# Phase D tail: prefetching all eight blocks of routed-expert results into the spent expert-weight buffers, and reordering the combine steps on VectorE

A Trainium2 kernel in raw Bass, reviewed for correctness before it was run.

## The reference

~~~python
import numpy as np
import jax
import jax.numpy as jnp
def _softmax(x, axis=-1):
    return jax.nn.softmax(x, axis=axis)
def _gelu(x):
    return jax.nn.gelu(x, approximate=True)
def _silu(x):
    return jax.nn.silu(x)
def _sigmoid(x):
    return jax.nn.sigmoid(x)
def _layernorm(x, axis=-1, eps=1e-05):
    m = jnp.mean(x, axis=axis, keepdims=True)
    v = jnp.var(x, axis=axis, keepdims=True)
    return (x - m) / jnp.sqrt(v + eps)
def _scatter_add(tgt, idx, src, axis=0):
    return tgt.at[idx].add(src)
def _segment_sum(src, seg, n):
    return jax.ops.segment_sum(src, seg, n)
kernel_name = 'mk_flamingo_gated_d2_seqx_r4_841d1a'
def setup_inputs(seed: int=0):
    np.random.seed(seed)
    _w = jnp.asarray
    def _rec_inputs():
        import jax
        import jax.numpy as jnp
        _rk = jax.random.key(seed)
        x = -0.0002928 + 1 * jax.random.normal(jax.random.fold_in(_rk, 1), (16, 256, 256), jnp.float32)
        _lenS = 256 - jax.random.randint(jax.random.fold_in(_rk, 7), (16,), 0, max(1, 256 // 4) + 1, jnp.int32)
        _lenS2 = 77 - jax.random.randint(jax.random.fold_in(_rk, 8), (16,), 0, max(1, 77 // 4) + 1, jnp.int32)
        _ctx_1024P = jax.random.normal(jax.random.fold_in(_rk, 11), (16, 16, 256), jnp.float32)
        _ctx_1024c = jax.random.dirichlet(jax.random.fold_in(_rk, 511), 0.3 * jnp.ones((16,), jnp.float32), (16, 77))
        _ctx_1024t = jnp.einsum('bsk,bkd->bsd', _ctx_1024c, _ctx_1024P)
        _ctx_1024t = _ctx_1024t * jax.lax.rsqrt(jnp.mean(jnp.square(_ctx_1024t)) + 1e-12) * 0.953939
        ctx_1024 = -1.39393e-06 + 0.999914 * (_ctx_1024t + 0.3 * jax.random.normal(jax.random.fold_in(_rk, 611), (16, 77, 256), jnp.float32))
        _g = jax.random.normal(jax.random.fold_in(_rk, 9001), (2, 2), jnp.float32)
        _g = jnp.sign(_g) * jnp.maximum(jnp.abs(_g), 1.0) + (_g == 0) * 1.0
        g_xattn = _g[0]
        g_ffn = _g[1]
        return (x, ctx_1024, g_xattn, g_ffn)
    x, ctx_1024, g_xattn, g_ffn = _rec_inputs()
    def _L0_xattn_setup():
        import jax, jax.numpy as jnp
        import numpy as np
        import math
        NUM_HEADS = 16
        key = jax.random.key(seed)
        ks = jax.random.split(key, 9)
        B, S, D = (2, 512, 256)
        hd = D // NUM_HEADS
        s_in = 1.0 / math.sqrt(D)
        return {'q': jax.random.normal(ks[0], (B, S, D), jnp.float32), 'k': jax.random.normal(ks[1], (B, S, D), jnp.float32), 'v': jax.random.normal(ks[2], (B, S, D), jnp.float32), 'Wq': jax.random.normal(ks[3], (D, D), jnp.float32) * s_in, 'bq': jnp.zeros((D,), jnp.float32), 'Wk': jax.random.normal(ks[4], (D, hd), jnp.float32) * s_in, 'bk': jnp.zeros((hd,), jnp.float32), 'Wv': jax.random.normal(ks[5], (D, hd), jnp.float32) * s_in, 'bv': jnp.zeros((hd,), jnp.float32)}
    _L0_xattn_all = _L0_xattn_setup()
    _L0_xattn_in = {k: v for k, v in _L0_xattn_all.items() if k in ('Wq', 'bq', 'Wk', 'bk', 'Wv', 'bv')}
    del _L0_xattn_all
    def _L0_ffn_setup():
        import jax, jax.numpy as jnp
        import numpy as np
        LN_EPS = 1e-05
        NORM_EPS = 1e-12
        def _layernorm(x, gamma, beta):
            mu = x.mean(axis=-1, keepdims=True)
            var = ((x - mu) ** 2).mean(axis=-1, keepdims=True)
            return (x - mu) * jax.lax.rsqrt(var + LN_EPS) * gamma + beta
        def _l2norm(x, axis):
            n = jnp.sqrt((x ** 2).sum(axis=axis, keepdims=True))
            return x / jnp.maximum(n, NORM_EPS)
        key = jax.random.key(seed)
        ks = jax.random.split(key, 4)
        B, N, D, E, S, H = (64, 64, 256, 16, 16, 64)
        x = jax.random.normal(ks[0], (B, N, D), dtype=jnp.float32)
        mu = jax.random.normal(ks[1], (D, E, S), dtype=jnp.float32) / np.sqrt(D)
        w1 = jax.random.normal(ks[2], (E, D, H), dtype=jnp.float32) * np.sqrt(2.0 / D)
        w2 = jax.random.normal(ks[3], (E, H, D), dtype=jnp.float32) * np.sqrt(2.0 / (H + D))
        return {'x': x, 'ln_gamma': jnp.ones((D,), jnp.float32), 'ln_beta': jnp.zeros((D,), jnp.float32), 'mu': mu, 'scale': jnp.ones((1,), jnp.float32), 'w1': w1, 'b1': jnp.zeros((E, H), jnp.float32), 'w2': w2, 'b2': jnp.zeros((E, D), jnp.float32)}
    _L0_ffn_all = _L0_ffn_setup()
    _L0_ffn_in = {k: v for k, v in _L0_ffn_all.items() if k in ('ln_gamma', 'ln_beta', 'mu', 'scale', 'w1', 'b1', 'w2', 'b2')}
    del _L0_ffn_all
    def _L1_xattn_setup():
        import jax, jax.numpy as jnp
        import numpy as np
        B, S, D, DFF = (4, 512, 256, 1024)
        EPS = 1e-05
        def layernorm(x, gamma, beta):
            mu = jnp.mean(x, axis=-1, keepdims=True)
            var = jnp.var(x, axis=-1, keepdims=True)
            return (x - mu) * jax.lax.rsqrt(var + EPS) * gamma + beta
        def attention(Q, K, V, causal):
            d_k = Q.shape[-1]
            scores = jnp.einsum('bqd,bkd->bqk', Q, K) / jnp.sqrt(jnp.asarray(d_k, Q.dtype))
            if causal:
                q_len, k_len = (scores.shape[-2], scores.shape[-1])
                mask = jnp.tril(jnp.ones((q_len, k_len), dtype=bool))
                scores = jnp.where(mask[None], scores, jnp.asarray(-jnp.inf, scores.dtype))
            w = jax.nn.softmax(scores, axis=-1)
            return jnp.einsum('bqk,bkd->bqd', w, V)
        key = jax.random.key(seed)
        ks = jax.random.split(key, 12)
        sd = 0.02
        return {'y': jax.random.normal(ks[0], (B, S, D), jnp.float32), 'Z': jax.random.normal(ks[1], (B, S, D), jnp.float32), 'w1': jax.random.normal(ks[2], (D, DFF), jnp.float32) * sd, 'b1': jnp.zeros((DFF,), jnp.float32), 'w2': jax.random.normal(ks[3], (DFF, D), jnp.float32) * sd, 'b2': jnp.zeros((D,), jnp.float32), 'g1': jnp.ones((D,), jnp.float32), 'beta1': jnp.zeros((D,), jnp.float32), 'g2': jnp.ones((D,), jnp.float32), 'beta2': jnp.zeros((D,), jnp.float32), 'g3': jnp.ones((D,), jnp.float32), 'beta3': jnp.zeros((D,), jnp.float32)}
    _L1_xattn_all = _L1_xattn_setup()
    _L1_xattn_in = {k: v for k, v in _L1_xattn_all.items() if k in ('w1', 'b1', 'w2', 'b2', 'g1', 'beta1', 'g2', 'beta2', 'g3', 'beta3')}
    del _L1_xattn_all
    def _L1_ffn_setup():
        import jax, jax.numpy as jnp
        import numpy as np
        D = 256
        H = 192
        E = 8
        K = 2
        NS = 2
        ROUTE_SCALE = 1.0
        def _gated_mlp(x, w1, w2):
            h = x @ w1.T
            y, g = jnp.split(h, 2, axis=-1)
            return y * jax.nn.silu(g) @ w2.T
        key = jax.random.key(seed)
        ks = jax.random.split(key, 6)
        s = 0.02
        return {'x': jax.random.normal(ks[0], (2, 256, D), jnp.float32), 'gate_w': jax.random.normal(ks[1], (E, D), jnp.float32) * s, 'W1': jax.random.normal(ks[2], (E, 2 * H, D), jnp.float32) * s, 'W2': jax.random.normal(ks[3], (E, D, H), jnp.float32) * s, 'Ws1': jax.random.normal(ks[4], (2 * NS * H, D), jnp.float32) * s, 'Ws2': jax.random.normal(ks[5], (D, NS * H), jnp.float32) * s}
    _L1_ffn_all = _L1_ffn_setup()
    _L1_ffn_in = {k: v for k, v in _L1_ffn_all.items() if k in ('gate_w', 'W1', 'W2', 'Ws1', 'Ws2')}
    del _L1_ffn_all
    return {'x': x, 'ctx_1024': ctx_1024, 'g_xattn': g_xattn, 'g_ffn': g_ffn, 'L0_xattn_Wq': _L0_xattn_in['Wq'], 'L0_xattn_bq': _L0_xattn_in['bq'], 'L0_xattn_Wk': _L0_xattn_in['Wk'], 'L0_xattn_bk': _L0_xattn_in['bk'], 'L0_xattn_Wv': _L0_xattn_in['Wv'], 'L0_xattn_bv': _L0_xattn_in['bv'], 'L0_ffn_ln_gamma': _L0_ffn_in['ln_gamma'], 'L0_ffn_ln_beta': _L0_ffn_in['ln_beta'], 'L0_ffn_mu': _L0_ffn_in['mu'], 'L0_ffn_scale': _L0_ffn_in['scale'], 'L0_ffn_w1': _L0_ffn_in['w1'], 'L0_ffn_b1': _L0_ffn_in['b1'], 'L0_ffn_w2': _L0_ffn_in['w2'], 'L0_ffn_b2': _L0_ffn_in['b2'], 'L1_xattn_w1': _L1_xattn_in['w1'], 'L1_xattn_b1': _L1_xattn_in['b1'], 'L1_xattn_w2': _L1_xattn_in['w2'], 'L1_xattn_b2': _L1_xattn_in['b2'], 'L1_xattn_g1': _L1_xattn_in['g1'], 'L1_xattn_beta1': _L1_xattn_in['beta1'], 'L1_xattn_g2': _L1_xattn_in['g2'], 'L1_xattn_beta2': _L1_xattn_in['beta2'], 'L1_xattn_g3': _L1_xattn_in['g3'], 'L1_xattn_beta3': _L1_xattn_in['beta3'], 'L1_ffn_gate_w': _L1_ffn_in['gate_w'], 'L1_ffn_W1': _L1_ffn_in['W1'], 'L1_ffn_W2': _L1_ffn_in['W2'], 'L1_ffn_Ws1': _L1_ffn_in['Ws1'], 'L1_ffn_Ws2': _L1_ffn_in['Ws2']}
def reference(x, ctx_1024, g_xattn, g_ffn, L0_xattn_Wq, L0_xattn_bq, L0_xattn_Wk, L0_xattn_bk, L0_xattn_Wv, L0_xattn_bv, L0_ffn_ln_gamma, L0_ffn_ln_beta, L0_ffn_mu, L0_ffn_scale, L0_ffn_w1, L0_ffn_b1, L0_ffn_w2, L0_ffn_b2, L1_xattn_w1, L1_xattn_b1, L1_xattn_w2, L1_xattn_b2, L1_xattn_g1, L1_xattn_beta1, L1_xattn_g2, L1_xattn_beta2, L1_xattn_g3, L1_xattn_beta3, L1_ffn_gate_w, L1_ffn_W1, L1_ffn_W2, L1_ffn_Ws1, L1_ffn_Ws2):
    import jax
    import jax.numpy as jnp
    def _L0_xattn_ref(q, k, v, Wq, bq, Wk, bk, Wv, bv):
        import jax, jax.numpy as jnp
        import numpy as np
        import math
        NUM_HEADS = 16
        B, S, D = q.shape
        H = NUM_HEADS
        hd = D // H
        qp = (q @ Wq + bq).reshape(B, H, S, hd)
        kp = k @ Wk + bk
        vp = v @ Wv + bv
        scale = 1.0 / math.sqrt(D)
        att = jnp.einsum('bhsd,btd->bhst', qp, kp) * scale
        att = jax.nn.softmax(att, axis=-1)
        out = jnp.einsum('bhst,btd->bhsd', att, vp)
        out = out.transpose(0, 2, 1, 3).reshape(B, S, D)
        return out
    def _L0_ffn_ref(x, ln_gamma, ln_beta, mu, scale, w1, b1, w2, b2):
        import jax, jax.numpy as jnp
        import numpy as np
        LN_EPS = 1e-05
        NORM_EPS = 1e-12
        def _layernorm(x, gamma, beta):
            mu = x.mean(axis=-1, keepdims=True)
            var = ((x - mu) ** 2).mean(axis=-1, keepdims=True)
            return (x - mu) * jax.lax.rsqrt(var + LN_EPS) * gamma + beta
        def _l2norm(x, axis):
            n = jnp.sqrt((x ** 2).sum(axis=axis, keepdims=True))
            return x / jnp.maximum(n, NORM_EPS)
        B, N, D = x.shape
        _, E, S = mu.shape
        xn = _layernorm(x, ln_gamma, ln_beta)
        x_unit = _l2norm(xn, axis=-1)
        mu_unit = _l2norm(mu, axis=0)
        logits = jnp.einsum('bnd,des->bnes', x_unit * scale, mu_unit)
        dispatch = jax.nn.softmax(logits, axis=1)
        combine = jax.nn.softmax(logits.reshape(B, N, E * S), axis=-1).reshape(B, N, E, S)
        slot_in = jnp.einsum('bnd,bnes->besd', xn, dispatch)
        h = jax.nn.gelu(jnp.einsum('besd,edh->besh', slot_in, w1) + b1[None, :, None, :], approximate=False)
        slot_out = jnp.einsum('besh,ehd->besd', h, w2) + b2[None, :, None, :]
        out = jnp.einsum('besd,bnes->bnd', slot_out, combine)
        return out
    def _L1_xattn_ref(y, Z, w1, b1, w2, b2, g1, beta1, g2, beta2, g3, beta3):
        import jax, jax.numpy as jnp
        import numpy as np
        B, S, D, DFF = (4, 512, 256, 1024)
        EPS = 1e-05
        def layernorm(x, gamma, beta):
            mu = jnp.mean(x, axis=-1, keepdims=True)
            var = jnp.var(x, axis=-1, keepdims=True)
            return (x - mu) * jax.lax.rsqrt(var + EPS) * gamma + beta
        def attention(Q, K, V, causal):
            d_k = Q.shape[-1]
            scores = jnp.einsum('bqd,bkd->bqk', Q, K) / jnp.sqrt(jnp.asarray(d_k, Q.dtype))
            if causal:
                q_len, k_len = (scores.shape[-2], scores.shape[-1])
                mask = jnp.tril(jnp.ones((q_len, k_len), dtype=bool))
                scores = jnp.where(mask[None], scores, jnp.asarray(-jnp.inf, scores.dtype))
            w = jax.nn.softmax(scores, axis=-1)
            return jnp.einsum('bqk,bkd->bqd', w, V)
        sa = attention(y, y, y, causal=True)
        y = layernorm(y + sa, g1, beta1)
        ca = attention(y, Z, Z, causal=False)
        y = layernorm(y + ca, g2, beta2)
        h = jax.nn.relu(jnp.einsum('bsd,df->bsf', y, w1) + b1)
        ff = jnp.einsum('bsf,fd->bsd', h, w2) + b2
        y = layernorm(y + ff, g3, beta3)
        return y
    def _L1_ffn_ref(x, gate_w, W1, W2, Ws1, Ws2):
        import jax, jax.numpy as jnp
        import numpy as np
        D = 256
        H = 192
        E = 8
        K = 2
        NS = 2
        ROUTE_SCALE = 1.0
        def _gated_mlp(x, w1, w2):
            h = x @ w1.T
            y, g = jnp.split(h, 2, axis=-1)
            return y * jax.nn.silu(g) @ w2.T
        x_shape = x.shape
        xf = x.reshape(-1, D)
        T = xf.shape[0]
        scores = jax.nn.softmax((xf @ gate_w.T).astype(jnp.float32), axis=-1)
        top_vals, top_idx = jax.lax.top_k(scores, K)
        weights = (top_vals * ROUTE_SCALE).astype(x.dtype)
        w_dense = jnp.zeros((T, E), x.dtype).at[jnp.arange(T)[:, None], top_idx].set(weights)
        h = jnp.einsum('td,ehd->teh', xf, W1)
        y, g = jnp.split(h, 2, axis=-1)
        eo = jnp.einsum('teh,edh->ted', y * jax.nn.silu(g), W2)
        z = jnp.einsum('te,ted->td', w_dense, eo)
        z = z + _gated_mlp(xf, Ws1, Ws2)
        return z.reshape(x_shape)
    x = x + jnp.tanh(g_xattn[0]) * _L0_xattn_ref(_layernorm(x, axis=-1), ctx_1024, ctx_1024, L0_xattn_Wq, L0_xattn_bq, L0_xattn_Wk, L0_xattn_bk, L0_xattn_Wv, L0_xattn_bv)
    x = x + jnp.tanh(g_ffn[0]) * _L0_ffn_ref(_layernorm(x, axis=-1), L0_ffn_ln_gamma, L0_ffn_ln_beta, L0_ffn_mu, L0_ffn_scale, L0_ffn_w1, L0_ffn_b1, L0_ffn_w2, L0_ffn_b2)
    x = x + jnp.tanh(g_xattn[1]) * _L1_xattn_ref(_layernorm(x, axis=-1), ctx_1024, L1_xattn_w1, L1_xattn_b1, L1_xattn_w2, L1_xattn_b2, L1_xattn_g1, L1_xattn_beta1, L1_xattn_g2, L1_xattn_beta2, L1_xattn_g3, L1_xattn_beta3)
    x = x + jnp.tanh(g_ffn[1]) * _L1_ffn_ref(_layernorm(x, axis=-1), L1_ffn_gate_w, L1_ffn_W1, L1_ffn_W2, L1_ffn_Ws1, L1_ffn_Ws2)
    return x
_drawn_inputs = setup_inputs
def setup_inputs(seed=0):
    import zlib
    import numpy as np
    out = dict(_drawn_inputs(seed))
    spreads = {'g_ffn': (-1.0, 0.6),
     'L0_xattn_bq': (0.0, 0.8),
     'L0_xattn_bk': (0.0, 2.0),
     'L0_xattn_bv': (0.0, 0.1),
     'L0_ffn_ln_gamma': (1.0, 0.6),
     'L0_ffn_ln_beta': (0.0, 0.8),
     'L0_ffn_b1': (0.0, 0.8),
     'L0_ffn_b2': (0.0, 0.655),
     'L1_xattn_b1': (0.0, 0.1),
     'L1_xattn_b2': (0.0, 0.1),
     'L1_xattn_g1': (1.0, 0.2),
     'L1_xattn_beta1': (0.0, 0.1),
     'L1_xattn_g2': (1.0, 0.2),
     'L1_xattn_beta2': (0.0, 0.1),
     'L1_xattn_g3': (1.0, 0.2),
     'L1_xattn_beta3': (0.0, 0.1)}
    factors = {'L0_ffn_mu': 45.222,
     'L1_ffn_gate_w': 8.0,
     'L1_ffn_W1': 8.0,
     'L1_ffn_W2': 8.0,
     'L1_ffn_Ws1': 8.0,
     'L1_ffn_Ws2': 8.0}
    for name, (base, spread) in spreads.items():
        noise = np.random.default_rng([zlib.crc32(name.encode()), seed]).standard_normal(out[name].shape)
        drawn = base * np.exp(spread * noise) if base else spread * noise
        out[name] = jnp.asarray(drawn.astype(out[name].dtype))
    for name, factor in factors.items():
        out[name] = (out[name] * factor).astype(out[name].dtype)
    return out
~~~

## The kernel before

This version passed the check below.

Parts that the change does not touch are left out, as marked.

~~~python
from contextlib import ExitStack
import concourse.bass as bass
from concourse import mybir
F32 = mybir.dt.float32
F32R = mybir.dt.float32r
F16 = mybir.dt.float16
BF16 = mybir.dt.bfloat16
U32 = mybir.dt.uint32
ALU = mybir.AluOpType
ACT = mybir.ActivationFunctionType
AX = mybir.AxisListType
P = 128
NB, S, D = 16, 256, 256
TT = S // P
KD = D // P
L = 77
G, HD = 16, 16
UG = 8
NE0, NS0, H0 = 16, 16, 64
SLOTS = NE0 * NS0
FF = 1024
FC = FF // P
NE1, H1 = 8, 192
SH = 384
SC = SH // P
CW = 2 * D + D
XW = 2 * 2 * H1 + 2 * D
TB = 512
NBLK = NB * S // TB
BT = TB // P
NT = NB * S // P
TOKENS = NB * S
XT = 2 * NT + NE1 - 1
ROW = D + 2
ROWS = NE1 * TOKENS + 14 * P
FILL = ROWS // P // (NB - 1)
LN_EPS = 1e-5
# ... lines 38 to 82 left out
class Kernel:
# ... lines 84 to 86 left out
    def sb(self, ctx, name, shape, dt=F32):
        return ctx.enter_context(self.nc.sbuf_tensor(name, shape, dt))
    def ps(self, ctx, name, shape, dt=F32):
        return ctx.enter_context(self.nc.psum_tensor(name, shape, dt))
    def sig(self, ctx, name, per=1, step=1):
        sem = ctx.enter_context(self.nc.semaphore(name))
# ... lines 93 to 103 left out
    def build(self):
        nc = self.nc
        self.sorted_rows = nc.dram_tensor("sorted_rows", [ROWS, ROW], F32, kind="Internal").ap()
        self.expert_out = nc.dram_tensor("expert_out", [2 * TOKENS, D], F32, kind="Internal").ap()
        with ExitStack() as whole:
# ... lines 109 to 111 left out
            self.minus_half = self.sb(whole, "minus_half", [P, 4])
            self.early = self.sb(whole, "early_weights", [P, NE0 * D])
            with ExitStack() as moe:
                self.CT = self.sb(moe, "combineT_all", [P, NB, TT, S])
# ... lines 116 to 118 left out
                self.b2 = self.sb(moe, "e_b2", [P, KD, NE0])
                half = self.early.shape[1] // 2
                self.w1 = self.early[:, 0:half].rearrange("p (k q h) -> p k q h", k=KD, h=P)
                self.w2 = self.early[:, half:2 * half].rearrange("p (q d) -> p q d", d=D)
                with ExitStack() as c:
                    self.phase_a(c)
# ... lines 125 to 139 left out
    def stage_shared(self, n):
        return self.early[:, n * CW:(n + 1) * CW]
    def stage_expert(self, e):
        first = 0 if e % 2 else SC * CW
        return self.early[:, first:first + XW]
    def phase_a(self, c):
        nc, ins = self.nc, self.ins
# ... lines 147 to 234 left out
        PRE, MID, OUT, MIX = range(4)
        def unit_steps(u):
            return [(MID, "scores_out", u), (MID, "exps", u), (MID, "high_part", u), (MID, "low_part", u)]
        order = [(MID, "scores", 0), (OUT, "turn_p", 3), (MID, "row_max", 0), (OUT, "probT_act", 3),
# ... lines 239 to 242 left out
                 (PRE, "ln1_apply"), (MIX, "neg_maxT"), (MID, "exps", 1), (OUT, "values", 3), (OUT, "out_sum", 2),
                 (MIX, "combine"), (OUT, "out_sum", 3), (MID, "high_part", 1), (MIX, "turn_comb"), (MIX, "dispatch"),
                 (MID, "scores", 2), (OUT, "out_rec"), (MIX, "normalise"), (MIX, "combineT_out"), (PRE, "kv"),
                 (MID, "low_part", 0), (MIX, "disp_scale"), (MID, "turn_p", 0), (MID, "row_max", 2),
# ... lines 247 to 359 left out
        def _(act):
# ... lines 361 to 415 left out
            def xuT_out(b):
                need(act, xut_mm, b)
                reuse(act, lt_mm, b)
                act.copy(xuT[:].rearrange("p k s -> p (k s)"), psR[:]).then_inc(xut_ev.sem, 1)
            def combine(b):
                need(act, nm_done, b, 1)
                reuse(act, ct_mm, b)
# ... lines 423 to 448 left out
            run(act, order, dict(kv_move=kv_move, zT_out=zT_out, q_out=q_out, exps=exps, probT_act=probT_act, unit=unit, disp_scale=disp_scale,
                                 high_part=high_part, squares=squares,
                                 xuT_out=xuT_out, combine=combine, dispatch=dispatch, combineT_out=combineT_out,
                                 disp_out=disp_out, slots_out=slots_out), NB)
        @block.vector
# ... lines 454 to 577 left out
        def _(pe):
# ... lines 579 to 638 left out
            def values(b, w):
# ... lines 640 to 648 left out
                W = 3 * (HD + 1)
# ... lines 650 to 690 left out
    def phase_b(self, c):
# ... lines 692 to 703 left out
        names = ["L1_xattn_g1", "L1_xattn_beta1", "L1_xattn_g2", "L1_xattn_beta2", "L1_xattn_g3", "L1_xattn_beta3", "L1_xattn_b2"]
        row_loads = [(self.rows[:, n, :], row(ins[name])) for n, name in enumerate(names)] + [(self.fb1[:], ins["fb1_cols"])]
        w1v = ins["L1_xattn_w1"].rearrange("(k p) f -> p k f", p=P)
        w2v = ins["L1_xattn_w2"].rearrange("(c p) d -> p c d", p=P)
# ... lines 708 to 714 left out
        def _(sp):
            for n, (src, _, _) in enumerate(stages):
                if n >= 2:
                    sp.wait_ge(wl_done.sem, n - 1)
# ... lines 719 to 775 left out
    def phase_c(self, c):
# ... lines 777 to 780 left out
        ISQ = float(D) ** -0.5
        YW = D + 2
# ... lines 783 to 793 left out
        E = sb("sa_exp", [P, 3, P])
# ... lines 795 to 829 left out
        SELF, CROSS, MLP, LAST = range(4)
# ... lines 831 to 913 left out
        def _(act):
# ... lines 915 to 958 left out
            def hidden_out(b, q):
# ... lines 960 to 964 left out
                for j in range(2):
                    c_ = 2 * q + j
                    last = act.activation(hf[:, q % 2, j, :], psH[:, q % 2, j, :], ACT.Relu, bias=fb1[:, c_:c_ + 1])
                last.then_inc(h_ev.sem, 1)
            run(act, order, dict(so_out=so_out, yT_out=yT_out, y1T_out=y1T_out, pcT_out=pcT_out, y2_hi=y2_hi,
                                 sa_exps=sa_exps, y0=y0, ca_exps=ca_exps, hidden_out=hidden_out), NB)
        @block.vector
        def _(dve):
# ... lines 973 to 1018 left out
            def sums1(b):
                need(dve, sao_mm, b)
                reuse(dve, r1_done, b)
                for t, bank in enumerate((psO, psT)):
                    last = dve.reciprocal(small["srec"][:, t:t + 1], bank[:, D:D + 1])
                last.then_inc(srec_done.sem, 1)
            def residual1(b):
                need(dve, srec_done, b)
                reuse(dve, lns["la"]["done"], b)
                for t, bank in enumerate((psO, psT)):
                    last = dve.scalar_tensor_tensor(out=r1[:, t, :], in0=bank[:, 0:D], scalar=small["srec"][:, t:t + 1],
                                                    in1=y[:, t, 0:D], op0=ALU.mult, op1=ALU.add)
# ... lines 1031 to 1112 left out
        def _(pe):
# ... lines 1114 to 1189 left out
                        last = mm3(psH[:, q % 2, j, :], w1h[:, k, cols], w1l[:, k, cols], y2h[:, k, :], y2l[:, k, :],
                                   k == 0, k == KD - 1)
                last.then_inc(h_mm.sem, 1)
            def mlp_out(b, q):
                need(pe, hl_done, b, q + 1)
                if q == 0:
                    reuse(pe, r3_done, b)
                for j in range(2):
                    c_ = 2 * q + j
                    for t in range(TT):
                        cols = slice(t * P, (t + 1) * P)
                        last = mm3(psF[:, t, :], hh[:, q % 2, j, cols], hl[:, q % 2, j, cols], w2h[:, c_, :], w2l[:, c_, :],
                                   c_ == 0 and t == 0, c_ == FC - 1, shared=True)
                last.then_inc(f2_mm.sem, 1)
            run(pe, order, dict(slot_outputs=slot_outputs, mix=mix, turn_y=turn_y, sa_scores=sa_scores, sa_out=sa_out,
                                turn_y1=turn_y1, ca_scores=ca_scores, turn_pc=turn_pc, ca_out=ca_out, turn_y2=turn_y2,
                                mlp_in=mlp_in, mlp_out=mlp_out), NB)
    def phase_d(self, c):
        nc, ins, ident = self.nc, self.ins, self.ident
        sb = lambda n, s, d=F32: self.sb(c, n, s, d)
        sig = lambda n, per=1, step=1: self.sig(c, n, per, step)
        X = self.X[:].rearrange("p (j a) t d -> p j (a t) d", j=NBLK)
        Y = self.out.rearrange("(j a) (t p) d -> p j (a t) d", p=P, j=NBLK)
        sorted_rows, expert_out = self.sorted_rows, self.expert_out
        early = self.early
        sh, sl = sb("s_weights_hi", [P, SC, CW], F32R), sb("s_weights_lo", [P, SC, CW], F32R)
        eh, el = sb("x_weights_hi", [P, NE1, XW], F32R), sb("x_weights_lo", [P, NE1, XW], F32R)
        router = sb("router", [P, KD, P])
        experts, token = sb("experts", [P, NE1]), sb("token", [P, NT])
        rung, tile_f = sb("rung", [P, NT]), sb("tile_f", [P, XT])
        base = sb("expert_base", [P, NE1])
        beforeb, onesb = sb("before", [P, P], BF16), sb("ones_b", [P, P], BF16)
        zn = sb("m_z", [P, 3, BT, ROW])
        zf = sb("m_zT", [P, KD, TB])
        zh, zl = sb("m_zT_hi", [P, 2, KD, TB], F32R), sb("m_zT_lo", [P, 2, KD, TB], F32R)
        bs, mv = sb("m_bs", [P, NT, 6]), sb("m_mv", [P, NT, 2])
        halves = sb("minus_halves", [P, 2 * BT])
        rs, nmr = sb("m_rs", [P, NT]), sb("m_minus_mean_rstd", [P, NT])
        top, topd = sb("top", [P, NT, 8]), sb("top_under", [P, NT, 8])
        idx, idxf = sb("top_idx", [P, BT, 8], U32), sb("top_idx_f", [P, BT, 2])
        pick = sb("pick", [P, 2, BT, NE1])
        hits = sb("hits", [P, BT, NE1], BF16)
        place, picked = sb("place", [P, BT, NE1]), sb("place_picked", [P, 2, BT, NE1])
        slot_f, slot_i = sb("slot_f", [P, 2, BT]), sb("slot_i", [P, 2, 2, BT], U32)
        count = sb("expert_count", [P, NE1])
        tiles, upto, tri = sb("expert_tiles", [P, NE1]), sb("tiles_up_to", [P, NE1]), sb("tiles_tri", [P, NE1, NE1])
        owner, gone = sb("tile_owner", [P, XT]), sb("tiles_gone", [P, XT])
        owner_i, row_f, row_i = sb("tile_expert", [P, XT], mybir.dt.int32), sb("tile_row_f", [P, XT]), sb("tile_row", [P, XT], mybir.dt.int32)
        aim, aim_i = sb("aim_f", [P, 6]), sb("aim", [P, 6], U32)
        tsum, gw = sb("top_sum", [P, NT]), sb("top_gated", [P, NT, 2])
        sg, hf = sb("silu", [P, 2, TB]), sb("m_hidden", [P, 2, TB])
        hh, hl = sb("m_hidden_hi", [P, 3, TB], F32R), sb("m_hidden_lo", [P, 3, TB], F32R)
        before, numbers = hf[:, 0, 0:P], hf[:, 1, :].bitcast(mybir.dt.int32)
        experts_i, token_i, rung_i, tile_i = (numbers[:, n * P:n * P + size] for n, size in enumerate((NE1, NT, NT, XT)))
        xo = early[:, 0:3 * D].rearrange("p (s d) -> p s d", d=D)
        past = early[:, 3 * D:3 * D + XT * NE1].rearrange("p (i e) -> p i e", e=NE1)
        rungs = early[:, 3 * D + XT * NE1:3 * D + (XT + NT) * NE1].rearrange("p (e n) -> p e n", n=NT)
        back = early[:, 0:2 * 2 * BT * D].rearrange("p (s i n) -> p s i n", s=2, i=2)
        psG, psU = self.ps(c, "m_gate", [P, 2, TB]), self.ps(c, "m_up", [P, 2, TB])
        psA = self.ps(c, "m_acc", [P, BT, D])
        psT, psR = self.ps(c, "m_turned", [P, TB]), self.ps(c, "m_router", [P, BT, P])
        xU = psG
        xH = psU
        xY = psA[:].rearrange("p (s a) d -> p s a d", s=2)
        xZ = (psT[:, 0:KD * P].rearrange("p (k q) -> p k q", q=P), psR[:, 0:KD, :])
        filled, made = sig("m_filled"), sig("m_made")
        gate_in, stage_in = sig("m_router_in", 1, 16), [sig(f"m_stage_in{j}", 1, 16) for j in range(2)]
        wsh_done, wsl_done, weh_done, wel_done = sig("m_wsh"), sig("m_wsl"), sig("m_weh"), sig("m_wel")
        st, mvd, rss, zn_done = sig("m_st"), sig("m_mvd"), sig("m_rss"), sig("m_zn")
        zt_mm, zf_ev, zh_done, zl_done, r_mm = sig("m_zt_mm"), sig("m_zf"), sig("m_zh"), sig("m_zl"), sig("m_r_mm")
        top_done, idx_done, pick_done, hits_done = sig("m_top"), sig("m_idx"), sig("m_pick"), sig("m_hits")
        tag_done, rank_mm, place_done, slot_done = sig("m_tag"), sig("m_rank_mm"), sig("m_place"), sig("m_slot")
        sent = [sig(f"m_sent{j}", 1, 16) for j in range(3)]
        up_mm, silu_ev, mul_done, hh_done, hl_done, dn_mm, res_done = (sig(f"m_{n}") for n in ("up_mm", "silu", "mul", "hh", "hl", "dn_mm", "res"))
        t_step = sig("m_table_step")
        table, gate_exp, gate_w = sig("m_table"), sig("m_gate_exp"), sig("m_gate_w")
        xz_in = [sig(f"x_z_in{j}", 1, 16) for j in range(BT)]
        aim_f_done, aim_done = sig("x_aim_f"), sig("x_aim")
        xt_mm, xh_done, xl_done, xu_mm, xs_ev, xm_done = (sig(f"x_{n}") for n in ("zt_mm", "zh", "zl", "up_mm", "silu", "mul"))
        xht_mm, xhh_done, xhl_done, xd_mm, xo_ev = (sig(f"x_{n}") for n in ("ht_mm", "hh", "hl", "dn_mm", "out_ev"))
        xo_out = [sig(f"x_sent{j}", 1, 16) for j in range(3)]
        back_in = [[sig(f"m_back_in{i}{j}", 1, 16) for j in range(2)] for i in range(2)]
        sum_done, o_out = sig("m_sum", 2), sig("m_o_out", 1, 16)
        FIRST, LAST = [0, 1, 3, 4, 6, 7], [2, 5]
        TURN = FIRST + LAST
        BESIDE = len(FIRST) * SC
        def units(s):
            return [u for u in range(2 * s - 1, 2 * s + 1) if u >= 0] if s < NBLK else list(range(2 * NBLK - 1, BESIDE))
        kept = expert_out.rearrange("(i j p t) d -> p i j (t d)", i=2, j=NBLK, p=P)
        block = c.enter_context(nc.Block())
        @block.sync
        def _(sp):
            sp.wait_ge(filled.sem, 1)
            sp.dma_start(router[:, :, 0:NE1], ins["gate_wT"].rearrange("(k p) e -> p k e", p=P)).then_inc(gate_in.sem, 16)
            for e in range(1, NE1):
                if e == 1:
                    sp.wait_ge(wsl_done.sem, SC)
                else:
                    sp.wait_ge(wel_done.sem, e - 1)
                sp.dma_start(self.stage_expert(e), ins["expert_chunks"][:, e]).then_inc(stage_in[e % 2].sem, 16)
            for j in range(3):
                sp.wait_ge(sent[j].sem, 16 * 2 * BT * len(range(j, NBLK, 3)))
            sp.wait_ge(table.sem, 3)
            for i in range(XT):
                r = sp.value_load(row_i[0:1, i:i + 1], min_val=0, max_val=ROWS - P)
                if i >= BT:
                    sp.wait_ge(xt_mm.sem, i - BT + 1)
                    sp.wait_ge(aim_f_done.sem, i - BT + 1)
                sp.dma_start(zn[:, 0, i % BT, :], sorted_rows[bass.ds(r, P), :]).then_inc(xz_in[i % BT].sem, 16)
            sp.wait_ge(wel_done.sem, NE1)
            for j in range(3):
                sp.wait_ge(xo_out[j].sem, 16 * len(range(j, XT, 3)))
            for c_, b in enumerate(TURN):
                if c_ >= 2:
                    sp.wait_ge(sum_done.sem, 2 * (c_ - 2) + 1)
                sp.dma_start(back[:, c_ % 2, 0], kept[:, 0, b]).then_inc(back_in[0][c_ % 2].sem, 16)
                if c_ >= 1:
                    sp.wait_ge(sum_done.sem, 2 * c_)
                    sp.dma_start(Y[:, TURN[c_ - 1]], X[:, TURN[c_ - 1]]).then_inc(o_out.sem, 16)
            sp.wait_ge(sum_done.sem, 2 * NBLK)
            sp.dma_start(Y[:, TURN[-1]], X[:, TURN[-1]]).then_inc(o_out.sem, 16)
            sp.wait_ge(o_out.sem, 16 * NBLK)
        @block.gpsimd
        def _(pool):
            pool.memset(router[:], 0.0)
            pool.memset(onesb[:], 1.0)
            pool.memset(halves[:], -0.5)
            pool.memset(before, 1.0)
            pool.iota(experts_i, pattern=[[1, NE1]], base=0, channel_multiplier=0)
            pool.iota(token_i, pattern=[[TB, NBLK], [1, BT]], base=-2 * TOKENS, channel_multiplier=BT)
            pool.iota(rung_i, pattern=[[P, NT]], base=0, channel_multiplier=0)
            pool.iota(tile_i, pattern=[[1, XT]], base=0, channel_multiplier=0).then_inc(filled.sem, 1)
            pool.wait_ge(filled.sem, 1)
            pool.affine_select(out=before, in_=before, compare_op=ALU.is_ge, fill=0.0, base=-1,
                               pattern=[[1, P]], channel_multiplier=-1).then_inc(filled.sem, 1)
            def rstd(h):
                cols = slice(2 * h * BT, 2 * (h + 1) * BT)
                pool.wait_ge(mvd.sem, 2 * (h + 1))
                alone(pool)
                pool.tensor_scalar(rs[:, cols], mv[:, cols, 1], LN_EPS, None, ALU.add).then_inc(rss.sem, 1)
                pool.wait_ge(rss.sem, 4 * h + 1)
                pool.tensor_tensor(rs[:, cols], rs[:, cols], halves[:], ALU.pow).then_inc(rss.sem, 1)
                pool.wait_ge(rss.sem, 4 * h + 2)
                alone(pool)
                pool.tensor_tensor(nmr[:, cols], mv[:, cols, 0], rs[:, cols], ALU.mult).then_inc(rss.sem, 1)
                pool.wait_ge(rss.sem, 4 * h + 3)
                alone(pool)
                pool.tensor_scalar(nmr[:, cols], nmr[:, cols], -1.0, None, ALU.mult).then_inc(rss.sem, 1)
            rstd(0)
            rstd(1)
            for s in range(NBLK):
                pool.wait_ge(slot_done.sem, s + 1)
                pool.wait_ge(tag_done.sem, s + 1)
                for i in range(2):
                    for t in range(BT):
                        pool.indirect_dma_start(out=sorted_rows[:, :], in_=zn[:, s % 3, t, :], in_offset=None,
                                                out_offset=bass.IndirectOffsetOnAxis(ap=slot_i[:, s % 2, i, t:t + 1], axis=0))\
                            .then_inc(sent[s % 3].sem, 16)
                if s in (0, 2):
                    rstd(s // 2 + 2)
            for i in range(XT):
                pool.wait_ge(aim_done.sem, i + 1)
                pool.wait_ge(xo_ev.sem, i + 1)
                pool.indirect_dma_start(out=expert_out[:, :], in_=xo[:, i % 3, :], in_offset=None,
                                        out_offset=bass.IndirectOffsetOnAxis(ap=aim_i[:, i % 6:i % 6 + 1], axis=0),
                                        bounds_check=2 * TOKENS - 1, oob_is_err=False).then_inc(xo_out[i % 3].sem, 16)
            for j in range(3):
                pool.wait_ge(xo_out[j].sem, 16 * len(range(j, XT, 3)))
            pool.wait_ge(wel_done.sem, NE1)
            for c_, b in enumerate(TURN):
                if c_ >= 2:
                    pool.wait_ge(sum_done.sem, 2 * (c_ - 2) + 2)
                pool.dma_start(back[:, c_ % 2, 1], kept[:, 1, b]).then_inc(back_in[1][c_ % 2].sem, 16)
        @block.scalar
        def _(act):
            def shared_hi(n):
                act.copy(sh[:, n, :], self.stage_shared(n)).then_inc(wsh_done.sem, 1)
            def expert_hi(e):
                if e >= 1:
                    act.wait_ge(stage_in[e % 2].sem, 16 * ((e + 1) // 2))
                act.copy(eh[:, e, :], self.stage_expert(e)).then_inc(weh_done.sem, 1)
            def apply(f, slot):
                act.wait_ge(rss.sem, 4 * (f // 2 + 1))
                for t in range(BT):
                    n = f * BT + t
                    last = act.activation(zn[:, slot, t, 0:D], X[:, f, t, :], ACT.Identity, bias=nmr[:, n:n + 1], scale=rs[:, n:n + 1])
                return last
            def rows_in(f):
                if f >= 3:
                    act.wait_ge(sent[f % 3].sem, 16 * 2 * BT * (f // 3))
                act.copy(zn[:, f % 3, :, D:D + 1], token[:, f * BT:(f + 1) * BT].rearrange("p (t a) -> p t a", a=1))
                apply(f, f % 3).then_inc(zn_done.sem, 1)
            def zf_out(f, k):
                act.wait_ge(zt_mm.sem, 2 * f + k + 1)
                if k == 0 and f >= 1:
                    act.wait_ge(r_mm.sem, f)
                    act.wait_ge(zl_done.sem, len([b for b in FIRST if b < f]))
                act.copy(zf[:, k, :], psT[:]).then_inc(zf_ev.sem, 1)
            def z_hi(b):
                act.wait_ge(zf_ev.sem, 2 * (b + 1))
                j = FIRST.index(b)
                if j >= 2:
                    act.wait_ge(up_mm.sem, (j - 1) * SC)
                act.copy(zh[:, j % 2], zf[:]).then_inc(zh_done.sem, 1)
            def silu(m):
                act.wait_ge(up_mm.sem, m + 1)
                if m >= 2:
                    act.wait_ge(mul_done.sem, m - 1)
                act.activation(sg[:, m % 2, :], psG[:, m % 2, :], ACT.Silu).then_inc(silu_ev.sem, 1)
            def hidden_hi(m):
                act.wait_ge(mul_done.sem, m + 1)
                if m >= 3:
                    act.wait_ge(dn_mm.sem, m - 2)
                act.copy(hh[:, m % 3, :], hf[:, m % 2, :]).then_inc(hh_done.sem, 1)
            act.wait_ge(made.sem, 2)
            rows_in(0)
            rows_in(1)
            for n in range(SC):
                shared_hi(n)
            zf_out(0, 0)
            zf_out(0, 1)
            z_hi(0)
            expert_hi(0)
            for s in range(NBLK + 1):
                first, *others = units(s)
                if s + 1 < NBLK:
                    zf_out(s + 1, 0)
                silu(first)
                if s + 1 < NBLK:
                    zf_out(s + 1, 1)
# ... lines 1420 to 1472 left out
            z_turned(0, 1)
            for m in range(BESIDE, NBLK * SC):
                silu(m)
                hidden_hi(m)
                if m == BESIDE:
                    z_turned(1, 0)
                    z_turned(1, 1)
        @block.vector
        def _(dve):
# ... lines 1482 to 1484 left out
            def expert_lo(e):
                dve.wait_ge(weh_done.sem, e + 1)
                dve.tensor_tensor(el[:, e, :], self.stage_expert(e), eh[:, e, :].bitcast(F32), ALU.subtract).then_inc(wel_done.sem, 1)
            def stats(f):
                alone(dve)
# ... lines 1490 to 1545 left out
            def hidden_lo(m):
                dve.wait_ge(hh_done.sem, m + 1)
                dve.tensor_tensor(hl[:, m % 3, :], hf[:, m % 2, :], hh[:, m % 3, :].bitcast(F32), ALU.subtract).then_inc(hl_done.sem, 1)
                if m % SC == 0 and m not in (0, BESIDE):
                    result(m // SC - 1)
            def result(j):
                b = TURN[j]
                dve.wait_ge(dn_mm.sem, (j + 1) * SC)
                for h in range(2):
# ... lines 1555 to 1629 left out
            def aims(i):
                dve.wait_ge(xz_in[i % BT].sem, 16 * (i // BT + 1))
                if i >= 6:
                    dve.wait_ge(aim_done.sem, i - 5)
                dve.scalar_tensor_tensor(out=aim[:, i % 6:i % 6 + 1], in0=zn[:, 0, i % BT, D + 1:D + 2], scalar=owner[:, i:i + 1],
                                         in1=zn[:, 0, i % BT, D:D + 1], op0=ALU.not_equal, op1=ALU.add).then_inc(aim_f_done.sem, 1)
                dve.wait_ge(aim_f_done.sem, i + 1)
                if i >= 6:
                    dve.wait_ge(xo_out[i % 3].sem, 16 * (i // 3 - 1))
                dve.tensor_scalar(aim_i[:, i % 6:i % 6 + 1], aim[:, i % 6:i % 6 + 1], 2.0, float(TOKENS), ALU.add, ALU.mult)\
                   .then_inc(aim_done.sem, 1)
            def x_zlo(i):
                dve.wait_ge(xh_done.sem, i + 1)
                dve.tensor_tensor(zl[:, i % 2, :, 0:P], xZ[i % 2], zh[:, i % 2, :, 0:P].bitcast(F32), ALU.subtract).then_inc(xl_done.sem, 1)
            def x_hidden(i):
                dve.wait_ge(xs_ev.sem, i + 1)
                if i >= 2:
                    dve.wait_ge(xht_mm.sem, i - 1)
                twice = lambda ap: spread(ap.rearrange("p (a h) -> p a h", a=1), 1, 2)
                dve.tensor_tensor(hf[:, i % 2, 0:P], xU[:, i % 2, 0:P], sg[:, i % 2, 0:P], ALU.mult)
                dve.tensor_tensor(hf[:, i % 2, P:2 * P].rearrange("p (a h) -> p a h", a=2), twice(xU[:, i % 2, P:H1]),
                                  twice(sg[:, i % 2, P:H1]), ALU.mult).then_inc(xm_done.sem, 1)
            def x_hlo(i):
                dve.wait_ge(xhh_done.sem, i + 1)
                dve.tensor_tensor(hl[:, i % 3, 0:P], xH[:, i % 2, 0:P], hh[:, i % 3, 0:P].bitcast(F32), ALU.subtract)
                dve.tensor_tensor(hh[H0:P, i % 3, P:2 * P], xH[H0:P, i % 2, P:2 * P], hh[H0:P, i % 3, P:2 * P].bitcast(F32),
                                  ALU.subtract).then_inc(xhl_done.sem, 1)
            x_zlo(0)
            x_zlo(1)
            aims(0)
            aims(1)
            for i in range(XT + 1):
                if i < XT:
                    x_hidden(i)
                if i + 2 < XT:
                    x_zlo(i + 2)
                    aims(i + 2)
                if i >= 1:
                    x_hlo(i - 1)
            dve.wait_ge(gate_exp.sem, 1)
            dve.tensor_reduce(tsum[:], topd[:], AX.X, ALU.add).then_inc(gate_w.sem, 1)
            dve.wait_ge(gate_w.sem, 1)
            dve.reciprocal(tsum[:], tsum[:]).then_inc(gate_w.sem, 1)
            dve.wait_ge(gate_w.sem, 2)
            dve.scalar_tensor_tensor(out=gw[:], in0=topd[:, :, 0:2], scalar=self.gates[:, 3:4],
                                     in1=spread(tsum[:].rearrange("p (n a) -> p n a", a=1), 2, 2), op0=ALU.mult, op1=ALU.mult)\
               .then_inc(gate_w.sem, 1)
            dve.wait_ge(gate_w.sem, 3)
            def z_lo_turned(q):
                j = len(FIRST) + q
                for k, turned in enumerate((psT[:], psR[:].rearrange("p t q -> p (t q)"))):
                    dve.wait_ge(zh_done.sem, len(FIRST) + 2 * q + k + 1)
                    last = dve.tensor_tensor(zl[:, j % 2, k, :], turned, zh[:, j % 2, k, :].bitcast(F32), ALU.subtract)
                last.then_inc(zl_done.sem, 1)
            def combine(c_):
                b = TURN[c_]
                for i in range(2):
                    dve.wait_ge(back_in[i][c_ % 2].sem, 16 * (c_ // 2 + 1))
                    if i == 1:
                        dve.wait_ge(sum_done.sem, 2 * c_ + 1)
                    for t in range(BT):
                        n = b * BT + t
                        last = dve.scalar_tensor_tensor(out=X[:, b, t, :], in0=back[:, c_ % 2, i, t * D:(t + 1) * D], scalar=gw[:, n, i:i + 1],
                                                        in1=X[:, b, t, :], op0=ALU.mult, op1=ALU.add)
                    last.then_inc(sum_done.sem, 1)
            z_lo_turned(0)
            for m in range(BESIDE, NBLK * SC):
                hidden(m)
                hidden_lo(m)
                if m == BESIDE:
                    z_lo_turned(1)
                combine(m - BESIDE)
            result(NBLK - 1)
            combine(NBLK - 2)
            combine(NBLK - 1)
        @block.tensor
        def _(pe):
            pe.wait_ge(gate_in.sem, 16)
            pe.wait_ge(made.sem, 2)
            def turn_z(f, k):
                if k == 0:
                    pe.wait_ge(zn_done.sem, f + 1)
                if f or k:
                    pe.wait_ge(zf_ev.sem, 2 * f + k)
                if k == 0 and f >= 2:
                    pe.wait_ge(place_done.sem, 4 * (f - 1))
                for t in range(BT):
                    last = pe.transpose(psT[:, t * P:(t + 1) * P], zn[:, f % 3, t, k * P:(k + 1) * P], ident[:])
                last.then_inc(zt_mm.sem, 1)
            def logits(f):
                pe.wait_ge(zf_ev.sem, 2 * (f + 1))
                if f >= 1:
                    pe.wait_ge(idx_done.sem, 2 * f)
                for t in range(BT):
                    for k in range(KD):
                        last = pe.matmul(psR[:, t, :], zf[:, k, t * P:(t + 1) * P], router[:, k, :], start=(k == 0), stop=(k == KD - 1))
                last.then_inc(r_mm.sem, 1)
            def ranks(f):
                pe.wait_ge(hits_done.sem, f + 1)
                if f + 1 < NBLK:
                    pe.wait_ge(zf_ev.sem, 2 * (f + 2))
                out = lambda a, b_: psT[:, a * NE1:b_ * NE1]
                pe.matmul(out(0, BT), beforeb[:], hits[:].rearrange("p t e -> p (t e)"), start=True, stop=False, skip_group_check=True)
                for t in range(BT):
                    last = pe.matmul(out(t + 1, BT + 1), onesb[:],
                                     spread(hits[:, t:t + 1, :], 1, BT - t), start=False, stop=(t == BT - 1), skip_group_check=True)
                last.then_inc(rank_mm.sem, 1)
            def up(m):
                j, n = m // SC, m % SC
                pe.wait_ge(wsl_done.sem, n + 1)
                pe.wait_ge(zl_done.sem, j + 1)
                if m >= 2:
                    pe.wait_ge(mul_done.sem, m - 1)
                for ps_, col in ((psG, D), (psU, 0)):
                    for k in range(KD):
                        cols = slice(col + k * P, col + (k + 1) * P)
                        out = ps_[:, m % 2, :]
                        pe.matmul(out, sh[:, n, cols], zh[:, j % 2, k, :], start=(k == 0), stop=False)
                        pe.matmul(out, sh[:, n, cols], zl[:, j % 2, k, :], start=False, stop=False)
                        last = pe.matmul(out, sl[:, n, cols], zh[:, j % 2, k, :], start=False, stop=(k == KD - 1))
                last.then_inc(up_mm.sem, 1)
            def down(m):
                j, n = m // SC, m % SC
                pe.wait_ge(hl_done.sem, m + 1)
                if n == 0 and j >= 1:
                    pe.wait_ge(res_done.sem, j)
                for t in range(BT):
                    cols = slice(t * P, (t + 1) * P)
                    pe.matmul(psA[:, t, :], hh[:, m % 3, cols], sh[:, n, 2 * D:CW], start=(n == 0 and t % 2 == 0), stop=False, skip_group_check=True)
                    pe.matmul(psA[:, t, :], hh[:, m % 3, cols], sl[:, n, 2 * D:CW], start=False, stop=False, skip_group_check=True)
                    last = pe.matmul(psA[:, t, :], hl[:, m % 3, cols], sh[:, n, 2 * D:CW], start=False, stop=(n == SC - 1), skip_group_check=True)
# ... lines 1761 to 1764 left out
            for s in range(NBLK + 1):
# ... lines 1766 to 1780 left out
                if not others:
                    logits(s + 1)
            down(BESIDE - 1)
            pe.wait_ge(table.sem, 3)
            pe.wait_ge(wel_done.sem, NE1)
# ... lines 1786 to 1797 left out
            def x_up(i):
# ... lines 1799 to 1804 left out
                for k in range(KD):
                    cols = (k * 2 * H1, (k + 1) * 2 * H1)
                    pe.matmul(out, zh[:, i % 2, k, 0:P], pick_w(eh, *cols), start=(k == 0), stop=False)
                    pe.matmul(out, zl[:, i % 2, k, 0:P], pick_w(eh, *cols), start=False, stop=False)
                    last = pe.matmul(out, zh[:, i % 2, k, 0:P], pick_w(el, *cols), start=False, stop=(k == KD - 1))
                last.then_inc(xu_mm.sem, 1)
            def x_hturn(i):
# ... lines 1812 to 1816 left out
            def x_down(i):
# ... lines 1818 to 1823 left out
                whole, half = (XW - 2 * D, XW - D), (XW - D, XW)
                pe.matmul(out, hh[:, i % 3, 0:P], pick_w(eh, *whole), start=True, stop=False)
                pe.matmul(out, hl[:, i % 3, 0:P], pick_w(eh, *whole), start=False, stop=False)
                pe.matmul(out, hh[:, i % 3, 0:P], pick_w(el, *whole), start=False, stop=False)
                pe.matmul(out, hh[:, i % 3, P:2 * P], pick_w(eh, *half), start=False, stop=False)
                pe.matmul(out, hh[:, i % 3, P:2 * P], pick_w(el, *half), start=False, stop=True).then_inc(xd_mm.sem, 1)
            x_owner(0)
            x_turn(0)
# ... lines 1832 to 1853 left out
            turn_last(0)
            for m in range(BESIDE, NBLK * SC):
                up(m)
                if m == BESIDE:
                    turn_last(1)
                else:
# ... lines 1860 to 1869 left out
def layout(inputs):
# ... lines 1871 to 1877 left out
    d["attention_consts"] = np.concatenate(
        [by_k(d.pop("L0_xattn_Wq")), by_k(np.tile(d.pop("L0_xattn_Wk"), (1, UG))), by_k(wv),
         columns(d.pop("L0_xattn_bq")), np.tile(d.pop("L0_xattn_bk"), UG).reshape(P, 1)], axis=1)
    d["row_consts"] = np.concatenate(
        [on_rows(np.tile(d.pop("L0_xattn_bv"), G)), on_rows(d.pop("L0_ffn_ln_gamma")), on_rows(d.pop("L0_ffn_ln_beta")),
# ... lines 1883 to 1899 left out
def kernel(**inputs):
# ... lines 1901 to 1904 left out
    ins = {name: nc.dram_tensor(name, a.shape, mybir.dt.from_np(a.dtype), kind="ExternalInput").ap()
           for name, a in arrays.items()}
    out = nc.dram_tensor("out", (NB, S, D), F32, kind="ExternalOutput").ap()
# ... lines 1908 to 1910 left out
~~~

## The change

Once the expert tiles are done, `eh` and `el` are dead. The change cuts them into eight landing buffers, one per token block, instead of two that rotate in `early`. SP and GpSimd can then issue every read-back DMA at once, with one semaphore per transfer and no wait on the combines. VectorE runs each `combine` ahead of the hidden work of the remaining shared-MLP chunks, and runs `combine(NBLK - 2)` while TensorE finishes the last down projection.

~~~diff
--- before.py
+++ after.py
@@ -1243,9 +1243,10 @@
         experts_i, token_i, rung_i, tile_i = (numbers[:, n * P:n * P + size] for n, size in enumerate((NE1, NT, NT, XT)))
         xo = early[:, 0:3 * D].rearrange("p (s d) -> p s d", d=D)
         past = early[:, 3 * D:3 * D + XT * NE1].rearrange("p (i e) -> p i e", e=NE1)
         rungs = early[:, 3 * D + XT * NE1:3 * D + (XT + NT) * NE1].rearrange("p (e n) -> p e n", n=NT)
-        back = early[:, 0:2 * 2 * BT * D].rearrange("p (s i n) -> p s i n", s=2, i=2)
+        spare = [w[:].rearrange("p e n -> p (e n)").bitcast(F32) for w in (eh, el)]
+        back = [spare[c // 4][:, c % 4 * 2 * BT * D:(c % 4 + 1) * 2 * BT * D].rearrange("p (i n) -> p i n", i=2) for c in range(NBLK)]
         psG, psU = self.ps(c, "m_gate", [P, 2, TB]), self.ps(c, "m_up", [P, 2, TB])
         psA = self.ps(c, "m_acc", [P, BT, D])
         psT, psR = self.ps(c, "m_turned", [P, TB]), self.ps(c, "m_router", [P, BT, P])
         xU = psG
@@ -1267,9 +1268,9 @@
         aim_f_done, aim_done = sig("x_aim_f"), sig("x_aim")
         xt_mm, xh_done, xl_done, xu_mm, xs_ev, xm_done = (sig(f"x_{n}") for n in ("zt_mm", "zh", "zl", "up_mm", "silu", "mul"))
         xht_mm, xhh_done, xhl_done, xd_mm, xo_ev = (sig(f"x_{n}") for n in ("ht_mm", "hh", "hl", "dn_mm", "out_ev"))
         xo_out = [sig(f"x_sent{j}", 1, 16) for j in range(3)]
-        back_in = [[sig(f"m_back_in{i}{j}", 1, 16) for j in range(2)] for i in range(2)]
+        back_in = [[sig(f"m_back_in{i}{j}", 1, 16) for j in range(NBLK)] for i in range(2)]
         sum_done, o_out = sig("m_sum", 2), sig("m_o_out", 1, 16)
         FIRST, LAST = [0, 1, 3, 4, 6, 7], [2, 5]
         TURN = FIRST + LAST
         BESIDE = len(FIRST) * SC
@@ -1299,16 +1300,12 @@
             sp.wait_ge(wel_done.sem, NE1)
             for j in range(3):
                 sp.wait_ge(xo_out[j].sem, 16 * len(range(j, XT, 3)))
             for c_, b in enumerate(TURN):
-                if c_ >= 2:
-                    sp.wait_ge(sum_done.sem, 2 * (c_ - 2) + 1)
-                sp.dma_start(back[:, c_ % 2, 0], kept[:, 0, b]).then_inc(back_in[0][c_ % 2].sem, 16)
-                if c_ >= 1:
-                    sp.wait_ge(sum_done.sem, 2 * c_)
-                    sp.dma_start(Y[:, TURN[c_ - 1]], X[:, TURN[c_ - 1]]).then_inc(o_out.sem, 16)
-            sp.wait_ge(sum_done.sem, 2 * NBLK)
-            sp.dma_start(Y[:, TURN[-1]], X[:, TURN[-1]]).then_inc(o_out.sem, 16)
+                sp.dma_start(back[c_][:, 0], kept[:, 0, b]).then_inc(back_in[0][c_].sem, 16)
+            for c_, b in enumerate(TURN):
+                sp.wait_ge(sum_done.sem, 2 * (c_ + 1))
+                sp.dma_start(Y[:, b], X[:, b]).then_inc(o_out.sem, 16)
             sp.wait_ge(o_out.sem, 16 * NBLK)
         @block.gpsimd
         def _(pool):
             pool.memset(router[:], 0.0)
@@ -1356,11 +1353,9 @@
             for j in range(3):
                 pool.wait_ge(xo_out[j].sem, 16 * len(range(j, XT, 3)))
             pool.wait_ge(wel_done.sem, NE1)
             for c_, b in enumerate(TURN):
-                if c_ >= 2:
-                    pool.wait_ge(sum_done.sem, 2 * (c_ - 2) + 2)
-                pool.dma_start(back[:, c_ % 2, 1], kept[:, 1, b]).then_inc(back_in[1][c_ % 2].sem, 16)
+                pool.dma_start(back[c_][:, 1], kept[:, 1, b]).then_inc(back_in[1][c_].sem, 16)
         @block.scalar
         def _(act):
             def shared_hi(n):
                 act.copy(sh[:, n, :], self.stage_shared(n)).then_inc(wsh_done.sem, 1)
@@ -1683,25 +1678,25 @@
                 last.then_inc(zl_done.sem, 1)
             def combine(c_):
                 b = TURN[c_]
                 for i in range(2):
-                    dve.wait_ge(back_in[i][c_ % 2].sem, 16 * (c_ // 2 + 1))
+                    dve.wait_ge(back_in[i][c_].sem, 16)
                     if i == 1:
                         dve.wait_ge(sum_done.sem, 2 * c_ + 1)
                     for t in range(BT):
                         n = b * BT + t
-                        last = dve.scalar_tensor_tensor(out=X[:, b, t, :], in0=back[:, c_ % 2, i, t * D:(t + 1) * D], scalar=gw[:, n, i:i + 1],
+                        last = dve.scalar_tensor_tensor(out=X[:, b, t, :], in0=back[c_][:, i, t * D:(t + 1) * D], scalar=gw[:, n, i:i + 1],
                                                         in1=X[:, b, t, :], op0=ALU.mult, op1=ALU.add)
                     last.then_inc(sum_done.sem, 1)
             z_lo_turned(0)
             for m in range(BESIDE, NBLK * SC):
+                combine(m - BESIDE)
                 hidden(m)
                 hidden_lo(m)
                 if m == BESIDE:
                     z_lo_turned(1)
-                combine(m - BESIDE)
+            combine(NBLK - 2)
             result(NBLK - 1)
-            combine(NBLK - 2)
             combine(NBLK - 1)
         @block.tensor
         def _(pe):
             pe.wait_ge(gate_in.sem, 16)
~~~

## The check

The check is the build for the chip, then a run in the instruction-level simulator with its race detector on. The run must end, and the outputs must be finite and agree with the reference within bounds. The ways it can end:

A. it passes
B. a data race: two accesses to the same memory (SBUF, PSUM or DRAM) that nothing orders, a PSUM bank conflict among them
C. a semaphore race: a wait that different increments can meet, or an increment or clear that is not ordered with a wait and can change what the wait sees
D. deadlock or hang: instructions wait on each other for ever, whether the build finds the cycle, the simulator stops, or the run times out
E. NaN or inf turns up in an output or on the way
F. wrong values: finite, but they differ from the reference by more than the check allows
G. a read of memory that was never written or still holds another tile's data, or an access out of bounds
H. the build refuses the kernel: no space, an operand or instruction that the hardware rules do not allow, or a check of the builder such as low-precision accumulation
I. the chip stops the program with an error

## The review, before the run

**Size and layout.** `XW` is 2·2·192 + 512 = 1280, so `eh` and `el` each hold 8·1280 = 10240 words per partition. Four buffers of 2·4·256 = 2048 words need 8192, so they fit. `back[c_][:, 0]` is [128, 1024], the shape of `kept[:, 0, b]`. Both sides of the DMA are F32 after the bitcast, so no cast reaches the SP queue.

**Reuse of `eh` and `el`.** The last readers are the TensorE matmuls of `x_up` and `x_down`. `x_down` signals `xd_mm`. The evacuation that signals `xo_ev` must follow it. GpSimd waits `xo_ev.sem, i + 1` before each scatter, and SP and GpSimd both wait for the full `xo_out[j]` counts before the first read-back. The weight split is closed by `wait_ge(wel_done.sem, NE1)` on both queues. Safe.

**Semaphores.** Each `back_in[i][c_]` gets one DMA of 16 and one wait for 16, so no two transfers share a count. The number of these semaphores grows from 4 to 16; phase D declares about 78 in all, under the 256 on the core, of which some are reserved. `sum_done` rises by two per combine, always in the order c = 0..7. The stores wait for 2(c_+1), up to 16, and `o_out` ends at 128. Safe.

**Deadlock.** The read-backs wait only for the expert phase, so `combine(0)` ahead of `hidden(18)` waits for nothing that VectorE still owes. Safe.

**Combine against result on `X`.** `result(j)` must fold the shared-MLP sum from `psA` into `X[:, TURN[j]]`, since `Y` is stored straight from `X`. `combine(j)` then reads and rewrites the same rows. Both run on VectorE, whose program order does not make a read after write safe: the Trainium skill's page "VectorE: DVE Perf Modes" reports stale reads between consecutive operations with no semaphore. The kernel follows that rule. `combine` puts `wait_ge(sum_done.sem, 2 * c_ + 1)` between its two passes, and the `gate_w` chain waits at every step.

- c = 0..5: the results belong to the earlier blocks, and many VectorE self-waits or cross-engine round trips lie between. Safe.
- c = 6: `result(6)` runs in `hidden_lo(21)`. `combine(4)` and `combine(5)` follow, and their `sum_done` self-waits cover it. Safe.
- c = 7: the old order was `result(7)`, `combine(6)`, `combine(7)`. The wait for `sum_done` ≥ 13 inside `combine(6)` came after an instruction issued later than `result(7)`, so it also proved that `result(7)` had finished. The new order is `combine(6)`, `result(7)`, `combine(7)`.

In the new order the first pass of `combine(7)` waits only for `back_in[0][7].sem, 16`. That DMA was issued long before and does not depend on `result(7)`. The wait for `sum_done` ≥ 15 comes only before the second pass. The last thing VectorE knows of itself comes through `dn_mm` ≥ 24, which reaches back to `hidden_lo(23)` and no further. So `in1=X[:, b, t, :]` with b = 5 reads rows that `result(7)` has just written, and the output rewrites them, with nothing between.

This is the place that deserves the least trust. A self-wait at the end of `result`, in lines not shown, would close it. TensorE's wait for `res_done` does not help VectorE.

**Other doubts.** F32 DMA writes into tensors declared F32R might offend a builder check on producers of float32r matmul operands. The numerics and the order of additions per block are unchanged.

Chances: A 16%, B 67%, C 2%, D 2%, E 1%, F 3%, G 1%, H 7%, I 1%.

Forecast: B

## The result

The version failed with a data race.

~~~text
RaceCondition: Single-core race (core 0)
READ(x_all) without proper synchronization with prior op WRITE(x_all) which is DVE instruction #2274, but this READ is only synchronized with DVE instructions through #2269.
Prior Instruction I-9222 : DVE TensorScalarPtr wait:S[m_dn_mm]>=24 out=[dt.float32@x_all_set+5120:[[8192, 128], [1, 512]]] in=[dt.float32@m_acc_set:[[1024, 128], [1, 512]], dt.float32@gates_set+3:[[4, 128], [1, 1]], dt.float32@x_all_set+5120:[[8192, 128], [1, 512]]] op0=AluOpType.mult reverse0=False op1=AluOpType.add reverse1=False apply_transpose=False is_tensor_scalar_addr=False is_scalar_tensor_tensor=True is_tensor_tensor_scan=False negate_second_output=False 
Current Instruction I-9225 : DVE TensorScalarPtr wait:S[m_back_in07]>=16 out=[dt.float32@x_all_set+5120:[[8192, 128], [1, 256]]] in=[dt.float32@x_weights_lo_set+6144:[[10240, 128], [1, 256]], dt.float32@top_gated_set+40:[[64, 128], [1, 1]], dt.float32@x_all_set+5120:[[8192, 128], [1, 256]]] op0=AluOpType.mult reverse0=False op1=AluOpType.add reverse1=False apply_transpose=False is_tensor_scalar_addr=False is_scalar_tensor_tensor=True is_tensor_tensor_scan=False negate_second_output=False 
  F
~~~

## The repair

A later version passed the same check. Against the failing version:

~~~diff
--- before.py
+++ after.py
@@ -1672,18 +1672,19 @@
             dve.wait_ge(gate_w.sem, 3)
             def z_lo_turned(q):
                 j = len(FIRST) + q
                 for k, turned in enumerate((psT[:], psR[:].rearrange("p t q -> p (t q)"))):
                     dve.wait_ge(zh_done.sem, len(FIRST) + 2 * q + k + 1)
                     last = dve.tensor_tensor(zl[:, j % 2, k, :], turned, zh[:, j % 2, k, :].bitcast(F32), ALU.subtract)
                 last.then_inc(zl_done.sem, 1)
             def combine(c_):
                 b = TURN[c_]
+                dve.wait_ge(res_done.sem, c_ + 1)
                 for i in range(2):
                     dve.wait_ge(back_in[i][c_].sem, 16)
                     if i == 1:
                         dve.wait_ge(sum_done.sem, 2 * c_ + 1)
                     for t in range(BT):
                         n = b * BT + t
                         last = dve.scalar_tensor_tensor(out=X[:, b, t, :], in0=back[c_][:, i, t * D:(t + 1) * D], scalar=gw[:, n, i:i + 1],
                                                         in1=X[:, b, t, :], op0=ALU.mult, op1=ALU.add)
                     last.then_inc(sum_done.sem, 1)
~~~

## Why

**The fault.** The change moved `combine(NBLK - 2)` from after `result(NBLK - 1)` to before it. The tail of the VectorE program became `combine(6)`, `result(7)`, `combine(7)`. `TURN[7]` is 5, so `result(7)` writes `X[:, 5]` and `combine(7)` reads and rewrites it. No wait that orders the two stands between them.

**Reading the message.**
- The current instruction waits for `m_back_in07` ≥ 16 and reads `x_weights_lo_set+6144`, which is buffer 7 % 4 = 3 of 2048 words. Its scalar is at `top_gated_set+40`, which is n = 20 times 2. This is `combine(7)`, i = 0, t = 0.
- The prior instruction waits for `m_dn_mm` ≥ 24, which is (7 + 1)·3, and writes 512 words from `x_all_set+5120`, which is block 5. It is the first half of `result(7)`.

**The instruction numbers.** That write is #2274. `combine(6)` has eight operations directly before it. If the tool numbers only the compute operations, they are #2266 to #2273. The first pass then ends at #2269 and raises `sum_done` to 13.

The second pass waits for 13 (`dve.wait_ge(sum_done.sem, 2 * c_ + 1)`). This is VectorE's latest proof about its own work, and it matches "only synchronized with DVE instructions through #2269". The wait for 15 comes only before the second pass of `combine(7)`. The wait on `back_in[0][7]` proves nothing about `result(7)`, because SP issues that transfer without regard to it.

**Why the earlier version passed.** There, `result(7)` preceded `combine(6)`. The `sum_done` ≥ 13 wait was met by an operation issued after `result(7)`, so it also covered that write. The order between `result` and `combine` rested on a wait placed for another pair of operations.

**The buffers are not the cause.** In the old scheme SP waited for `sum_done` ≥ 2·5 + 1 = 11 before the read-back for c = 7, and before that, for the store in its trip c = 6, for `sum_done` ≥ 2·6 = 12. These reach back only to the end of `combine(5)`, before `result(7)` in the new order. By this reading the reorder alone would have raced with the old buffers too; not run.

**The repair.** One line is added, `dve.wait_ge(res_done.sem, c_ + 1)`, at the head of `combine`. For c = 7 it holds the first read of `X[:, 5]` until the eighth `result` has signalled.

This is a cure and not a silencer: it names the producer of the data and is met by that producer's completion. The increment of `res_done` lies in lines not shown, but TensorE's `pe.wait_ge(res_done.sem, j)` implies one per `result`, and the passing run agrees. For c = 6, `result(6)` runs inside `hidden_lo(21)`, earlier in VectorE's order. The run also ended, so no trip waits for a `result` that VectorE has yet to issue.

The eight buffers, the sixteen `back_in` semaphores, the new SP and GpSimd loops and the early combines all stay in the passing version.

**Not settled.** The message names only the first pair found. Whether the second half of `result(7)` would also have been reported against t = 2 and 3 is not shown, though the same gap covers it. Restoring the old order of the last three calls with the new buffers should also work; not run.

## On a chip

Harm on the chip is possible but not shown: the Trainium skill's page "VectorE: DVE Perf Modes" reports stale same-engine reads between consecutive operations with no semaphore, and says that one intervening VectorE operation removed them. By `for h in range(2)` and the 512-word output in the message, each half of `result(7)` has at least one VectorE operation between its write and the first read of it, so the measured failure may not appear. Nothing shown guarantees that, and the numbers were not compared in the failing run.

## The review in hindsight

The review forecast B and named the exact pair: the write of block 5 in `result(7)` against `in1=X[:, b, t, :]` in the first pass of `combine(7)`. The deciding step was to ask, for each c, which wait covered `result` before `combine`. It saw that in the old order the `sum_done` ≥ 13 wait did so only because `combine(6)` was issued after `result(7)`.

One detail is wrong. It says "The last thing VectorE knows of itself comes through `dn_mm` ≥ 24, which reaches back to `hidden_lo(23)` and no further." The self-wait for `sum_done` ≥ 13 inside `combine(6)` lies after `hidden_lo(23)` in VectorE's order and reaches further, to the end of that combine's first pass. The tool's "#2269" fits this. Both points precede `result(7)`, so the conclusion stands.

## What to carry to other kernels

When calls on one engine are reordered, list for each read after write and each overwrite the wait that covered it before, and check that the wait still stands before the later access and that its producer is the earlier access itself, or a compute instruction or drain that comes after it. A self-wait placed for one pair of operations may silently cover another pair, and that cover can be lost when the calls move. On VectorE, program order alone is not enough. Let the consumer wait on its own producer's semaphore, as `res_done` does in the repair.
